# A change to a kernel

A Trainium2 kernel in raw Bass for eight cores. Each change is traced through the code before it is run; then its result is given, and at the end why.

## The inputs

From the reference program:

~~~python
kernel_name = 'mk_macaron_d1_jaxref_1024_a3c2a1'
def setup_inputs(seed: int = 0):
    np.random.seed(seed)
    _w = jnp.asarray
    def _L0_attn_setup():
        import jax, jax.numpy as jnp
        import numpy as np
        import math
        N_HEADS, D_HEAD, D_MODEL = (16, 64, 1024)
        B, S = (4, 2048)
        NEG_MASK = -100000.0
        key = jax.random.key(seed)
        ks = jax.random.split(key, 9)
        bound = math.sqrt(6.0 / (D_MODEL + D_HEAD))
        def w(k):
            return jax.random.uniform(k, (N_HEADS, D_MODEL, D_HEAD), jnp.float32, -bound, bound)
        return {'x': jax.random.normal(ks[0], (B, S, D_MODEL), jnp.float32), 'Q_w': w(ks[1]), 'Q_b': jnp.zeros((N_HEADS, D_HEAD), jnp.float32), 'K_w': w(ks[2]), 'K_b': jnp.zeros((N_HEADS, D_HEAD), jnp.float32), 'V_w': w(ks[3]), 'V_b': jnp.zeros((N_HEADS, D_HEAD), jnp.float32), 'O_w': jax.random.uniform(ks[4], (N_HEADS, D_HEAD, D_MODEL), jnp.float32, -bound, bound), 'O_b': jnp.zeros((D_MODEL,), jnp.float32)}
    _L0_attn_in = _L0_attn_setup()
    def _L0_ffn_setup():
        import jax, jax.numpy as jnp
        import numpy as np
        D_MODEL, D_FF, RANK = (1024, 4096, 256)
        B, S = (4, 4096)
        key = jax.random.key(seed)
        ks = jax.random.split(key, 7)
        return {'x': jax.random.normal(ks[0], (B, S, D_MODEL), dtype=jnp.float32), 'U1': jax.random.normal(ks[1], (D_MODEL, RANK), dtype=jnp.float32) * 0.02, 'V1': jax.random.normal(ks[2], (RANK, D_FF), dtype=jnp.float32) * 0.02, 'b1': jnp.zeros((D_FF,), dtype=jnp.float32), 'U2': jax.random.normal(ks[3], (D_FF, RANK), dtype=jnp.float32) * 0.02, 'V2': jax.random.normal(ks[4], (RANK, D_MODEL), dtype=jnp.float32) * 0.02, 'b2': jnp.zeros((D_MODEL,), dtype=jnp.float32)}
    _L0_ffn_in = _L0_ffn_setup()
    _d = {
        "L0_attn_x": _L0_attn_in["x"],
        "L0_attn_Q_w": _L0_attn_in["Q_w"],
        "L0_attn_Q_b": _L0_attn_in["Q_b"],
        "L0_attn_K_w": _L0_attn_in["K_w"],
        "L0_attn_K_b": _L0_attn_in["K_b"],
        "L0_attn_V_w": _L0_attn_in["V_w"],
        "L0_attn_V_b": _L0_attn_in["V_b"],
        "L0_attn_O_w": _L0_attn_in["O_w"],
        "L0_attn_O_b": _L0_attn_in["O_b"],
        "L0_ffn_U1": _L0_ffn_in["U1"],
        "L0_ffn_V1": _L0_ffn_in["V1"],
        "L0_ffn_b1": _L0_ffn_in["b1"],
        "L0_ffn_U2": _L0_ffn_in["U2"],
        "L0_ffn_V2": _L0_ffn_in["V2"],
        "L0_ffn_b2": _L0_ffn_in["b2"],
    }
    _x0 = _d["L0_attn_x"]
    _d["L0_attn_x"] = jax.random.normal(jax.random.fold_in(jax.random.key(seed), 1), (8, 2048, 1024), dtype=_x0.dtype)
    del _x0
    return _d
~~~

## The kernel

This version passes the check below. Parts that the changes do not touch are left out, as marked.

~~~python
import numpy as np
import ml_dtypes
import concourse.bass as bass
import concourse.mybir as mybir
from concourse.bass_utils import run_bass_kernel_spmd
F32 = mybir.dt.float32
BF16 = mybir.dt.bfloat16
AF = mybir.ActivationFunctionType
OP = mybir.AluOpType
AX = mybir.AxisListType
S = 2048
D = 1024
NM = D // 128
NP = 8
RK = 256
DF = 4096
NF = DF // 128
TC = 512
NCH = S // TC
EPS = 1e-5
KB = 1024
LAG = 3
C_B1, C_B2, C_QB, C_KB, C_OB, NCOL = 0, 32, 40, 48, 56, 64
class Signal:
    def __init__(self, name, step=1):
        self.name, self.step = name, step
        self.sem, self.n, self.value = None, 0, {}
    def begin(self, nc):
        self.sem, self.n = (nc.alloc_semaphore(self.name) if nc else None), 0
    def mark(self, key):
        self.n += self.step
        self.value[key] = self.n
        return self.sem, self.step
    def at(self, key):
        return self.sem, self.value.get(key, 0)
class Counting:
    def same(self, *args, **kw):
        return self
# ... lines 39 to 41 left out
    def __init__(self, e):
        self.e, self.seen = e, {}
    def wait_ge(self, sem, value):
        if value > self.seen.get(id(sem), 0):
            self.seen[id(sem)] = value
            self.e.wait_ge(sem, value)
def build_nc():
    nc = bass.Bass("TRN2", target_bir_lowering=False, dynamic_dma_scratch_size=2048)
    def dram(name, shape, dt=F32, kind="ExternalInput"):
        return nc.dram_tensor(name, shape, dt, kind=kind).ap()
# ... lines 52 to 70 left out
    def region(size):
        o = pos[0]
        pos[0] += size
        assert pos[0] <= 229344, pos[0]
        return o
    def at(name, shape, dt, off):
        return nc.alloc_sbuf_tensor_at(name, [128] + shape, dt, offset=off)
    R_X, R_YB, R_AT = region(64 * KB), region(32 * KB), region(32 * KB)
    R_V, R_QK, R_PT, R_W = region(24 * KB), region(24 * KB), region(8 * KB), region(16 * KB)
    R_SQ, R_RS, R_VAR = region(8 * KB), region(4 * KB), region(4 * KB)
    R_C = region(5 * KB)
    x = at("x", [NCH, NM, TC], F32, R_X)
    yb = at("yb", [NCH, NM, TC], BF16, R_YB)
    attn = at("attn", [NCH, NP, TC], BF16, R_AT)
    sq = at("sq", [NM, TC], BF16, R_SQ)
# ... lines 86 to 89 left out
    cols = at("cols", [NCOL], F32, R_C + 2 * KB)
    small = at("small", [32], F32, R_C + 2 * KB + 256)
    vbr = at("vbr", [512], F32, R_C + 3 * KB)
    ones = cbf[:, 0, :]
    blk2 = cbf[:, 1, :]
    mask = cbf[:, 2:4, :]
    epsc = small[:, 0:1]
# ... lines 97 to 100 left out
    ps = nc.alloc_psum_tensor("ps", [128, 8, 512], F32)
# ... lines 102 to 105 left out
    NST = 6
# ... lines 107 to 110 left out
    sq1 = at("sq1", [NM, TC], BF16, R_W + 8 * KB)
    mean2 = at("mean2", [TC], F32, R_V + 12 * KB)
    xc = at("xc", [2, 2, TC], F32, R_V + 14 * KB)
    V = [at(f"V{i}", [16, 2, 192], BF16, R_V + 12 * KB * i) for i in range(2)]
    QZ = [at(f"QZ{i}", [2, S], BF16, R_QK + 12 * KB * i) for i in range(2)]
    KM = [at(f"KM{i}", [S], BF16, R_QK + 12 * KB * i + 8 * KB) for i in range(2)]
    pt = at("pt", [4, 2, TC], BF16, R_PT)
    wqk = at("wqk", [2, NM, 128], BF16, R_W)
    wvb = at("wvb", [NM, 256], BF16, R_W + 4 * KB)
    wst = at("wst", [2, NM, 128], F32, R_W + 8 * KB)
    nsq_a = at("nsq_a", [4, TC], BF16, R_SQ)
    nsq_b = at("nsq_b", [4, TC], BF16, R_PT)
    LR = [at("LR0", [TC], F32, R_RS + 2 * KB), at("LR1", [TC], F32, R_VAR + 2 * KB)]
# ... lines 124 to 133 left out
    def flat(ap):
        return ap.rearrange("p a b -> p (a b)")
    def tiles(n, c):
        return (yb[:, c] if n < 3 else xb3[c % 2][:, :, :]), (sq1 if n == 1 and c else sq)
    plan = []
    def do(name, *args):
        plan.append((name,) + args)
    bank_n = [0]
    def main_bank():
        bank_n[0] += 1
        return 6 + bank_n[0] % 2
    def side_bank():
        return 6 + (bank_n[0] + 1) % 2
    def qk_units(p, which, ch, q="dve"):
        b = main_bank()
        for k in range(NM):
            do("qk", p, which, ch, k, b, q)
            yield
    def v_units(gr, kt0):
        b = main_bank()
        for u in range(8):
            do("v", gr, kt0, u, b)
            yield
    def o_units(c, m, b=None):
        b = main_bank() if b is None else b
        for k in range(NP):
            do("o", c, m, k, b)
            yield
    def norm_units(p, which, ch):
        do("norm", p, which, ch, side_bank())
        yield
    def bound_units(p):
        do("bound_out", p, side_bank())
        yield
    def mid(p, main, which):
        for u, _ in enumerate(main, 1):
            yield
            if u == 4:
                for w, ch in which:
                    yield from norm_units(p, w, ch)
    def go(units):
        for _ in units:
            pass
    extra = {}
    def put(c, s, name, *args):
        extra.setdefault(NF * c + s, []).append((name,) + args)
    def ffn_steps(n):
        g_end = NCH * NF
        for g in range(g_end + 2):
            if g < g_end:
                do("v1", n, g)
            for name, *args in extra.pop(g, []):
                if name == "go":
                    go(args[0]())
                else:
                    do(name, *args)
            if g >= 2:
                u = g - 2
                if u % NF == 1:
                    do("u2", n, u - 1)
                if u % NF:
                    do("u2", n, u)
        assert not extra
# ... lines 197 to 212 left out
    put(0, 31, "cast_v2")
    for c in range(1, NCH):
        for m in range(8):
            put(c, 3 + (3 * m) // 2, "tile", 1, c - 1, m, (7, 5, 6)[m % 3])
            if m % 2:
                put(c, 3 + (3 * m) // 2, "prep", 2, c - 1, m // 2)
        put(c, 17, "stat", 2, c - 1, 7, 5)
# ... lines 220 to 228 left out
            if i < 2:
                put(c, 26 + (3 * i) // 2, "center", c - 1, i + 2)
    put(1, 9, "keep")
    put(1, 20, "v_ones", 0)
    put(2, 20, "q_zeros", 1)
    put(3, 1, "load_qk", 0, 0)
    put(3, 1, "load_qk", 0, 1)
    put(3, 1, "load_vb", 0)
    put(3, 1, "load_cf")
    for w in range(2):
        put(3, 6 + w, "cast_qk", 0, w)
    for j in range(2):
        put(3, 14, "load_v", 0, j)
        put(3, 20, "cast_v", 0, j)
    for kt in (0, 2):
        put(3, 23, "go", lambda kt=kt: v_units(0, kt))
    for w in range(2):
        put(3, 24, "load_qk", 1, w)
    ffn_steps(1)
    do("q_zeros", 0)
    go(qk_units(0, 0, 0))
    for m in range(NM):
        do("tile", 1, 3, m, (5, 3, 4, 0, 1, 2)[m % 6])
        if m % 2:
            do("prep", 2, 3, m // 2)
    for kt in (4, 6, 8):
        go(v_units(0, kt))
    do("stat", 2, 3, 5, 3)
    for i in range(2):
        do("center", 3, i)
    do("root2")
    go(qk_units(0, 1, 0, "act"))
    go(mid(0, qk_units(0, 0, 1), [(0, 0)]))
    for i in range(4):
        do("scale", 3, i)
        if i < 2:
            do("center", 3, i + 2)
    do("v_ones", 1)
    go(mid(0, qk_units(0, 1, 1, "act"), [(1, 0)]))
    go(mid(0, qk_units(0, 0, 2), [(0, 1)]))
    go(mid(0, qk_units(0, 1, 2, "act"), [(1, 1)]))
    go(mid(0, v_units(0, 10), [(0, 2)]))
    go(mid(0, qk_units(0, 0, 3), [(1, 2)]))
    go(qk_units(0, 1, 3, "act"))
    go(mid(0, v_units(0, 12), [(0, 3)]))
    go(mid(0, v_units(0, 14), [(1, 3)]))
    do("bound", 0)
    go(bound_units(0))
    ORDER = [(0, 0), (1, 0), (0, 1), (1, 1), (2, 0), (2, 1), (3, 0), (3, 1)]
    ORDER7 = [(0, 0), (0, 1), (1, 0), (1, 1), (2, 0), (2, 1), (3, 0), (3, 1)]
    steps = []
# ... lines 280 to 283 left out
    NS = len(steps)
    pair_end = {p: max(i for i in range(NS) if steps[i][0] == p) for p in range(NP)}
    def window(p):
        gr = p // 2 + 1
# ... lines 288 to 293 left out
        def last_norm():
            yield from norms[7]
            do("bound", p + 1)
        side = dict(zip((1, 2, 4, 5, 6, 7, 8) if gr < 4 else (1, 2, 3, 4, 5, 6, 7), norms))
        after = {}
# ... lines 299 to 316 left out
        for n, main in enumerate(mains):
# ... lines 318 to 365 left out
    def pull(upto):
        nonlocal acc
        while acc < upto:
            if next(win, "end") == "end":
                return
            acc += 1
# ... lines 372 to 425 left out
    def signal(name, step=1):
        signals.append(Signal(name, step))
        return signals[-1]
    ld_cb, ld_cf, ld_cols, ld_vb = (signal("ld_" + n, 16) for n in ("cb", "cf", "cols", "vb"))
    ld_x = [[signal(f"ld_x{c}{i}", 16) for i in range(4)] for c in range(NCH)]
    ld_stg = [signal(f"ld_stg{i}", 16) for i in range(NST)]
    ld_wst = [signal(f"ld_wst{i}", 16) for i in range(2)]
    ld_wos = [signal(f"ld_wos{i}", 16) for i in range(3)]
    kept = {n: signal("kept_" + n, 16) for n in ("v1", "u2", "u1", "v2")}
    again = {n: signal("again_" + n, 16) for n in ("v1", "u2", "u1", "v2")}
    stored = signal("stored", 16)
    u1_colsum, mean_mm, square_mm, u1_mm, v1_mm, u2_mm, v2_mm = (signal(n) for n in (
        "u1_colsum", "mean_mm", "square_mm", "u1_mm", "v1_mm", "u2_mm", "v2_mm"))
    qk_mm, v_mm, norm_mm, bound_mm, s_mm, av_mm, o_mm = (signal(n) for n in (
        "qk_mm", "v_mm", "norm_mm", "bound_mm", "s_mm", "av_mm", "o_mm"))
    sq_act, mean_sq, mean_kept, root_ln, root, gelu, qm_act, k_act = (signal(n) for n in (
        "sq_act", "mean_sq", "mean_kept", "root_ln", "root", "gelu", "qm_act", "k_act"))
    bound_ln, bound_root, exped, den_ln, den_inv = (signal(n) for n in (
        "bound_ln", "bound_root", "exped", "den_ln", "den_inv"))
    u1_cast, u1_ready, v1_cast, v2_cast, b2_half = (signal(n) for n in (
        "u1_cast", "u1_ready", "v1_cast", "v2_cast", "b2_half"))
    xb_dve, sq_dve, var_dve, pb_dve, qm_dve, x_add, y_dve = (signal(n) for n in (
        "xb_dve", "sq_dve", "var_dve", "pb_dve", "qm_dve", "x_add", "y_dve"))
    x_centered, qk_dve, nsq_dve, nmax_dve, bound_dve, nbias_dve, v_dve, attn_dve, wo_dve, x_attn = (
        signal(n) for n in ("x_centered", "qk_dve", "nsq_dve", "nmax_dve", "bound_dve", "nbias_dve",
                            "v_dve", "attn_dve", "wo_dve", "x_attn"))
    eps_set, u2_cast, xb_pool, sq_pool, w_cast, ones_set, zeros_set, masked = (signal(n) for n in (
        "eps_set", "u2_cast", "xb_pool", "sq_pool", "w_cast", "ones_set", "zeros_set", "masked"))
    def xb_made(n, c, i):
        return (xb_pool if n == 2 and c == NCH - 1 else xb_dve).at((n, c, i))
    def sq_made(n, c, i):
        if (n, c) == (1, 0) or (n, c) == (2, NCH - 1):
            return sq_act.at((n, c, i))
        return (sq_dve if n == 1 else sq_pool).at((n, c, i))
    def root_made(n, c):
        if n == 1:
            return root.at((1, c - 1) if c else (1, -1))
        if n == 2:
            return root.at((1, c + 1))
        return root.at((3, c))
    def qk_made(p, which, ch):
        return (k_act if which == 1 and p == 0 else qk_dve).at((p, which, ch))
    def pt_made(i):
        return (masked if steps[i][3] >= steps[i][4] - 2 else exped).at(i)
    def sq_before(n, c):
        if n == 1:
            return (1, c - 1) if c > 1 else None
        if n == 2:
            return (2, c - 1) if c else (1, 0)
        return (3, c - 1) if c else None
    STG = [("u1", 0), ("u1", 1)] + [(k, j) for j in range(8) for k in ("v1", "u2")] + [("v2", 0), ("v2", 1)]
    SLOT = {key: n % NST for n, key in enumerate(STG)}
    STG_CAST = {"u1": u1_ready, "v1": v1_cast, "u2": u2_cast, "v2": v2_cast}
    PIECE = {("q", p): (0, wqk[:, 0]) for p in range(NP)} | {("k", p): (1, wqk[:, 1]) for p in range(NP)} | {
        ("v", gr, j): (j, wvb[:, :, 128 * j:128 * (j + 1)]) for gr in range(4) for j in range(2)}
    FFN = {1: (u1b, v1b, u2b, v2b, hb, pb, qm), 3: (u1c, v1c, u2c, v2c, hb2, pb2, qm2)}
    def tensor(e):
        w = Waiter(e)
        freed = {}
        def bank(b):
            if b in freed:
                sig, key = freed[b]
                w.wait_ge(*sig.at(key))
        def sums(n, c, b, src, sig):
            for k in range(NM):
                if sig is mean_mm:
                    w.wait_ge(*xb_made(n, c, k // 2))
                else:
                    w.wait_ge(*sq_made(n, c, k // 2))
                i = e.matmul(ps[:, b, :], ones, src[:, k, :], start=(k == 0), stop=(k == NM - 1))
            i.then_inc(*sig.mark((n, c)))
        def u1_half(n, c, m, b):
            bank(b)
            if n == 1:
                w.wait_ge(*u1_ready.at(1))
            else:
                w.wait_ge(*again["u1"].at(0))
            u1 = FFN[n][0]
            for k in range(NM):
                i = e.matmul(ps[:, b, :], u1[:, k, 128 * m:128 * (m + 1)], tiles(n, c)[0][:, k, :],
                             start=(k == 0), stop=(k == NM - 1))
            i.then_inc(*u1_mm.mark((n, c, m)))
            freed[b] = pb_dve, (n, c, m)
# ... lines 509 to 513 left out
        freed[0] = u1_ready, 1
        def first_sums(i, b, src):
            for k in (2 * i, 2 * i + 1):
                mm = e.matmul(ps[:, b, :], ones, src[:, k, :], start=(k == 0), stop=(k == NM - 1))
            return mm
# ... lines 519 to 535 left out
        freed[5], freed[6] = (mean_sq, (1, 0)), (var_dve, (1, 0))
        freed[7], freed[3] = (pb_dve, (1, 0, 0)), (pb_dve, (1, 0, 1))
        for name, *a in plan:
# ... lines 539 to 590 left out
                bank(b2)
                sums(n, c, b2, tiles(n, c)[1], square_mm)
                freed[b1], freed[b2] = (mean_kept if n == 2 else mean_sq, (n, c)), (var_dve, (n, c))
            elif name == "stat_mean":
                n, c, b = a
                bank(b)
                sums(n, c, b, tiles(n, c)[0], mean_mm)
# ... lines 598 to 615 left out
            elif name == "qk":
                p, which, ch, k, b, q = a
                if k == 0:
                    w.wait_ge(*w_cast.at(("qk"[which], p)))
                    w.wait_ge(*y_dve.at((ch, 3)))
                    bank(b)
                i = e.matmul(ps[:, b, :], wqk[:, which, k, :], yb[:, ch, k, :], start=(k == 0), stop=(k == NM - 1))
                if k == NM - 1:
                    i.then_inc(*qk_mm.mark((p, which, ch)))
                    freed[b] = (k_act if q == "act" else qk_dve), (p, which, ch)
            elif name == "norm":
                p, which, ch, b = a
                w.wait_ge(*nsq_dve.at((p, which, ch)))
# ... lines 629 to 642 left out
            elif name == "v":
                gr, kt0, u, b = a
                if u == 0:
                    w.wait_ge(*w_cast.at(("v", gr, 1)))
                    w.wait_ge(*y_dve.at((kt0 // 4, 3)))
                    bank(b)
                kt = kt0 + u // 4
                o, t = 256 * (u // 4), 128 * (kt % 4)
                for k in (2 * (u % 4), 2 * (u % 4) + 1):
                    i = e.matmul(ps[:, b, o:o + 256], yb[:, kt // 4, k, t:t + 128], wvb[:, k, :],
# ... lines 653 to 703 left out
    def scalar(e):
        w = Waiter(e)
        def mean_square(n, c):
            s = 1 if n == 2 else 0
            w.wait_ge(*mean_mm.at((n, c)))
            if n == 2:
                w.wait_ge(*y_dve.at((c - 1, 3)))
            else:
                w.wait_ge(*pb_dve.at((n, c - 1, 1)))
            e.activation(rstd[:, s, :], ps[:, MEAN_BANK[n, c], :], AF.Square).then_inc(*mean_sq.mark((n, c)))
            if n == 2:
                for key in STG[-NST:]:
                    w.wait_ge(*STG_CAST[key[0]].at(key[1]))
                w.wait_ge(*x_centered.at((c - 1, 3)))
                e.activation(mean2[:, :], ps[:, MEAN_BANK[n, c], :], AF.Copy).then_inc(*mean_kept.mark((n, c)))
        def inverse(lo, hi, key):
            e.activation(var[:, lo:hi, :], var[:, lo:hi, :], AF.Ln, bias=epsc).then_inc(*root_ln.mark(key))
            w.wait_ge(*root_ln.at(key))
            e.activation(rstd[:, lo:hi, :], var[:, lo:hi, :], AF.Exp, scale=-0.5).then_inc(*root.mark(key))
# ... lines 723 to 732 left out
        for name, *a in plan:
# ... lines 734 to 755 left out
            elif name == "prep":
                n, c, i = a
                if (n, c) == (2, NCH - 1):
                    w.wait_ge(*xb_made(n, c, i))
                    w.wait_ge(*square_mm.at(sq_before(n, c)))
                    e.activation(sq[:, 2 * i:2 * i + 2, :], yb[:, c, 2 * i:2 * i + 2, :],
                                 AF.Square).then_inc(*sq_act.mark((n, c, i)))
            elif name == "stat":
                mean_square(a[0], a[1])
            elif name == "stat_mean_sq":
                mean_square(*a)
            elif name == "break1":
# ... lines 768 to 771 left out
                if hi == 2:
                    w.wait_ge(*var_dve.at((2, c - 1)))
                inverse(lo, hi, (1, c))
            elif name == "root2":
                w.wait_ge(*var_dve.at((2, NCH - 1)))
                inverse(1, 2, (1, NCH))
            elif name == "root3":
# ... lines 779 to 784 left out
            elif name == "qk":
                p, which, ch, k, b, q = a
                if k == NM - 1 and q == "act":
                    w.wait_ge(*qk_mm.at((p, which, ch)))
                    w.wait_ge(*zeros_set.at((1, 1)))
                    e.activation(KM[1][:, TC * ch:TC * (ch + 1)], ps[:, b, :], AF.Identity,
                                 bias=cols[:, C_KB + p:C_KB + p + 1]).then_inc(*k_act.mark((p, which, ch)))
            elif name == "bound":
                p = a[0]
                w.wait_ge(*bound_dve.at((p, 2)))
# ... lines 795 to 828 left out
    def vector(e):
        w = Waiter(e)
        def cast_x(n, c, i):
            xb = tiles(n, c)[0]
            e.tensor_copy(xb[:, 2 * i:2 * i + 2, :], x[:, c, 2 * i:2 * i + 2, :]).then_inc(*xb_dve.mark((n, c, i)))
        def variance(n, c):
            s = 1 if n == 2 else 0
            w.wait_ge(*mean_sq.at((n, c)))
            w.wait_ge(*square_mm.at((n, c)))
            e.tensor_tensor(var[:, s, :], ps[:, SQUARE_BANK[n, c], :], rstd[:, s, :],
                            OP.subtract).then_inc(*var_dve.mark((n, c)))
        def scale_p(n, c, m, b):
            w.wait_ge(*u1_mm.at((n, c, m)))
            w.wait_ge(*root_made(n, c))
            if c >= 2:
                w.wait_ge(*v1_mm.at((n, NF * (c - 1) - 1)))
            elif n == 3:
                for j in range(5, 8):
                    w.wait_ge(*wo_dve.at(j))
            e.tensor_tensor(FFN[n][5][:, c % 2, m, :], ps[:, b, :], rstd[:, 0, :],
                            OP.mult).then_inc(*pb_dve.mark((n, c, m)))
# ... lines 850 to 863 left out
        def cast_v1(j):
            w.wait_ge(*ld_stg[SLOT["v1", j]].at(("v1", j)))
            e.tensor_copy(flat(v1b[:, j]), stg[:, SLOT["v1", j], :]).then_inc(*v1_cast.mark(j))
# ... lines 867 to 872 left out
        for name, *a in plan:
# ... lines 874 to 889 left out
                    e.tensor_copy(v2b[:, r, :], stg[:, SLOT["v2", r], :]).then_inc(*v2_cast.mark(r))
# ... lines 891 to 939 left out
            elif name == "scale":
                c, i = a
                w.wait_ge(*root_made(2, c))
                w.wait_ge(*mean_mm.at((2, c)))
                for j in range(4):
                    w.wait_ge(*sq_made(2, c, j))
                w.wait_ge(*x_centered.at((c, i)))
                e.tensor_tensor(yb[:, c, 2 * i:2 * i + 2, :], xc[:, i % 2],
                                rstd[:, 1:2, :].broadcast_to([128, 2, TC]), OP.mult).then_inc(*y_dve.mark((c, i)))
            elif name == "center":
                c, i = a
                w.wait_ge(*x_add.at((1, c, NM - 1)))
                w.wait_ge(*mean_kept.at((2, c)))
                w.wait_ge(*y_dve.at((c, i - 2) if i >= 2 else (c - 1, i + 2)))
                e.tensor_tensor(xc[:, i % 2], x[:, c, 2 * i:2 * i + 2, :],
                                mean2[:, :].unsqueeze(1).broadcast_to([128, 2, TC]),
                                OP.subtract).then_inc(*x_centered.mark((c, i)))
            elif name == "qk":
# ... lines 958 to 963 left out
                if q == "dve":
# ... lines 965 to 975 left out
                    else:
                        i = e.tensor_scalar(KM[s][:, csl], ps[:, b, :], cols[:, C_KB + p:C_KB + p + 1], None, OP.add)
                    i.then_inc(*qk_dve.mark((p, which, ch)))
                w.wait_ge(*qk_made(p, which, ch))
                if NSQ[p, which, ch] < 4:
                    for key in ("v1", "u2", "u1", "v2"):
                        w.wait_ge(*kept[key].at(0))
                else:
                    w.wait_ge(*norm_mm.at(NSQ_KEY[NSQ[p, which, ch] - 4]))
                if which == 0:
                    for h in range(2):
# ... lines 987 to 995 left out
                e.tensor_reduce(nmax[:, j:j + 1], ps[:, b, :], AX.X, OP.max).then_inc(*nmax_dve.mark((p, which, ch)))
            elif name == "bound":
                p = a[0]
                w.wait_ge(*nmax_dve.at((p, 1, 3)))
                e.tensor_reduce(ucol[:, 0:2], nmax.rearrange("p (a b) -> p a b", a=2), AX.X,
                                OP.max).then_inc(*bound_dve.mark((p, 0)))
                w.wait_ge(*bound_dve.at((p, 0)))
                e.scalar_tensor_tensor(ucol[:, 2:3], ucol[:, 0:1], 1e-12, ucol[:, 1:2],
# ... lines 1004 to 1047 left out
    def gpsimd(e):
        w = Waiter(e)
        def cast_u2(j):
            w.wait_ge(*ld_stg[SLOT["u2", j]].at(("u2", j)))
            e.tensor_copy(flat(u2b[:, 4 * j:4 * j + 4, :]), stg[:, SLOT["u2", j], :]).then_inc(*u2_cast.mark(j))
        def cast_weight(key):
            slot, dst = PIECE[key]
            e.tensor_copy(dst, wst[:, slot]).then_inc(*w_cast.mark(key))
        e.memset(epsc, EPS).then_inc(*eps_set.mark(0))
        cast_u2(0)
        for name, *a in plan:
            if name == "cast_w":
                cast_u2(a[0])
            elif name == "prep":
# ... lines 1062 to 1068 left out
                elif n > 1:
# ... lines 1070 to 1072 left out
                    else:
                        for key in NSQ_KEY[-4:]:
                            w.wait_ge(*norm_mm.at(key))
                    e.tensor_tensor(sqn[:, 2 * i:2 * i + 2, :], t, t, OP.mult).then_inc(*sq_pool.mark((n, c, i)))
            elif name == "v_ones":
                for key in STG[-NST:]:
                    w.wait_ge(*STG_CAST[key[0]].at(key[1]))
                if a[0] == 1:
                    w.wait_ge(*y_dve.at((NCH - 1, 3)))
                e.memset(V[a[0]][:, :, :, 64:128], 1.0).then_inc(*ones_set.mark(a[0]))
            elif name == "q_zeros":
                s = a[0]
                if s == 0:
                    w.wait_ge(*u2_mm.at((1, NCH * NF - 1)))
                    w.wait_ge(*gelu.at((1, NCH * NF - 1)))
                    w.wait_ge(*w_cast.at(("v", 0, 1)))
                w.wait_ge(*sq_pool.at((2, s and 1 or 2, 3)))
                for h in range(2):
                    if h:
                        w.wait_ge(*zeros_set.at((s, 0)))
                    e.memset(QZ[s][64 - 64 * h:128 - 64 * h, h, :], 0.0).then_inc(*zeros_set.mark((s, h)))
                w.wait_ge(*zeros_set.at((s, 1)))
            elif name == "cast_qk":
                p, which = a
                key = ("qk"[which], p)
                w.wait_ge(*ld_wst[which].at(key))
                if p:
                    w.wait_ge(*qk_mm.at((p - 1, which, NCH - 1)))
                cast_weight(key)
            elif name == "cast_v":
                gr, j = a
                w.wait_ge(*ld_wst[j].at(("v", gr, j)))
                if gr:
                    w.wait_ge(*v_mm.at((gr - 1, 14)))
                cast_weight(("v", gr, j))
# ... lines 1108 to 1115 left out
    def sync(e):
        w = Waiter(e)
        staged = []
        stood = {}
        def load_x(c, i):
            e.dma_start(x[:, c, 2 * i:2 * i + 2, :], d_x[c, :, 2 * i:2 * i + 2, :]).then_inc(*ld_x[c][i].mark(0))
        def stage(key, src):
            n = len(staged)
            if n >= NST:
                was = STG[n - NST]
                w.wait_ge(*STG_CAST[was[0]].at(was[1]))
            assert STG[n] == key
            staged.append(key)
            e.dma_start(stg[:, n % NST, :], src).then_inc(*ld_stg[n % NST].mark(key))
        def load_w(j):
            stage(("v1", j), flat(d_v1[j]))
            stage(("u2", j), flat(d_u2[j]))
        def load_weight(key, src):
            slot = PIECE[key][0]
            if slot in stood:
                w.wait_ge(*w_cast.at(stood[slot]))
            else:
                w.wait_ge(*square_mm.at((1, NCH - 1)))
            stood[slot] = key
            e.dma_start(wst[:, slot], src).then_inc(*ld_wst[slot].mark(key))
        def load_wo(m):
            if m >= 3:
                w.wait_ge(*wo_dve.at(m - 3))
            w.wait_ge(*av_mm.at(pair_end[5]))
            e.dma_start(wos[:, m % 3], d_wo[m]).then_inc(*ld_wos[m % 3].mark(m))
# ... lines 1146 to 1210 left out
                e.dma_start(d_out[c, :, m, :], x[:, c, m, :]).then_inc(*stored.mark((c, m)))
        w.wait_ge(*stored.at((NCH - 1, NM - 1)))
    MEAN_BANK, SQUARE_BANK = {(1, 0): 5}, {(1, 0): 6}
    NSQ, NSQ_KEY = {}, []
    UNIT = {it: (p, c, h) for p, c, h, r, n, it in steps}
    for name, *a in plan:
        if name == "stat":
            MEAN_BANK[a[0], a[1]], SQUARE_BANK[a[0], a[1]] = a[2], a[3]
        elif name == "stat_mean":
            MEAN_BANK[a[0], a[1]] = a[2]
        elif name == "stat_square":
            SQUARE_BANK[a[0], a[1]] = a[2]
        elif name == "qk" and a[3] == NM - 1:
            NSQ[tuple(a[:3])] = len(NSQ_KEY)
            NSQ_KEY.append(tuple(a[:3]))
    for program in (sync, tensor, scalar, vector, gpsimd):
        program(Counting())
    for s in signals:
        s.begin(nc)
# ... lines 1230 to 1239 left out
    def proj(w):
        w = w.transpose(1, 0, 2).reshape(NM, 128, NP, 128)
        return np.ascontiguousarray(w.transpose(2, 1, 0, 3))
    cols = np.zeros((128, NCOL), np.float32)
# ... lines 1244 to 1257 left out
        u1=c(f("ffn_U1").reshape(2, 4, 128, RK).transpose(0, 2, 1, 3)),
        v1=c(f("ffn_V1").reshape(2, 128, 8, 512).transpose(2, 1, 0, 3)),
        u2=c(f("ffn_U2").reshape(8, 4, 128, RK).transpose(0, 2, 1, 3)),
        v2=c(f("ffn_V2").reshape(2, 128, D)),
        wq=proj(f("attn_Q_w")), wk=proj(f("attn_K_w")), wv=proj(f("attn_V_w")),
        wo=c(f("attn_O_w").reshape(NP, 128, NM, 128).transpose(2, 1, 0, 3)),
        cols=cols, vb=c(f("attn_V_b").reshape(1, D)),
        cbf=cbf.astype(ml_dtypes.bfloat16), cf=cf)
    return [dict(common, x=c(x[b].reshape(NCH, TC, NM, 128).transpose(0, 3, 2, 1))) for b in range(8)]
def kernel(**inputs):
    in_maps = host_inputs(inputs)
    nc = build_nc()
    res = run_bass_kernel_spmd(nc, in_maps, core_ids=list(range(8)))
    out = np.empty((8, S, D), np.float32)
    for b in range(8):
        out[b] = res.results[b]["out"].transpose(0, 3, 2, 1).reshape(S, D)
    return out
~~~

## The check

Each version is built for the chip and then run in the instruction-level simulator with its race detector on. The run must end, and the outputs must be finite and agree with the reference within bounds. A version can fail by a data race, a semaphore race, a deadlock, NaN or inf, wrong values, a read of memory that it has not written, or a refusal by the build. The simulator fills memory that was never written with NaN and refuses most reads of bytes that still belong to an earlier tile.

## Change 1, to the kernel above

~~~diff
--- before.py
+++ after.py
@@ -1,3 +1,4 @@
+from itertools import islice
 import numpy as np
 import ml_dtypes
 import concourse.bass as bass
@@ -111,6 +112,8 @@
     sq1 = at("sq1", [NM, TC], BF16, R_W + 8 * KB)
     mean2 = at("mean2", [TC], F32, R_V + 12 * KB)
     xc = at("xc", [2, 2, TC], F32, R_V + 14 * KB)
+    xcl = at("xcl", [2, 2, TC], F32, R_W + 8 * KB)
+    wst0 = at("wst0", [3, NM, 128], F32, R_V)
     V = [at(f"V{i}", [16, 2, 192], BF16, R_V + 12 * KB * i) for i in range(2)]
     QZ = [at(f"QZ{i}", [2, S], BF16, R_QK + 12 * KB * i) for i in range(2)]
     KM = [at(f"KM{i}", [S], BF16, R_QK + 12 * KB * i + 8 * KB) for i in range(2)]
@@ -144,13 +147,13 @@
         return 6 + bank_n[0] % 2
     def side_bank():
         return 6 + (bank_n[0] + 1) % 2
-    def qk_units(p, which, ch, q="dve"):
-        b = main_bank()
+    def qk_units(p, which, ch, q="dve", b=None):
+        b = main_bank() if b is None else b
         for k in range(NM):
             do("qk", p, which, ch, k, b, q)
             yield
-    def v_units(gr, kt0):
-        b = main_bank()
+    def v_units(gr, kt0, b=None):
+        b = main_bank() if b is None else b
         for u in range(8):
             do("v", gr, kt0, u, b)
             yield
@@ -165,14 +168,8 @@
     def bound_units(p):
         do("bound_out", p, side_bank())
         yield
-    def mid(p, main, which):
-        for u, _ in enumerate(main, 1):
-            yield
-            if u == 4:
-                for w, ch in which:
-                    yield from norm_units(p, w, ch)
-    def go(units):
-        for _ in units:
+    def go(units, n=None):
+        for _ in islice(units, n):
             pass
     extra = {}
     def put(c, s, name, *args):
@@ -184,7 +181,7 @@
                 do("v1", n, g)
             for name, *args in extra.pop(g, []):
                 if name == "go":
-                    go(args[0]())
+                    go(*args)
                 else:
                     do(name, *args)
             if g >= 2:
@@ -213,7 +210,7 @@
     put(0, 31, "cast_v2")
     for c in range(1, NCH):
         for m in range(8):
-            put(c, 3 + (3 * m) // 2, "tile", 1, c - 1, m, (7, 5, 6)[m % 3])
+            put(c, 3 + (3 * m) // 2, "tile", 1, c - 1, m, (7, 5, 6)[m % 3] if c < NCH - 1 else (7, 5)[m % 2])
             if m % 2:
                 put(c, 3 + (3 * m) // 2, "prep", 2, c - 1, m // 2)
         put(c, 17, "stat", 2, c - 1, 7, 5)
@@ -229,51 +226,80 @@
             if i < 2:
                 put(c, 26 + (3 * i) // 2, "center", c - 1, i + 2)
     put(1, 9, "keep")
-    put(1, 20, "v_ones", 0)
+    put(1, 20, "load_vb", 0)
+    put(1, 20, "load_cf")
+    for w in range(2):
+        put(1, 20, "load_qk", 0, w)
+        put(2, 1 + w, "cast_qk", 0, w)
+    for j in range(2):
+        put(1, 20, "load_v", 0, j)
+        put(2, 6 + 3 * j, "cast_v", 0, j)
+    put(2, 14, "v_ones", 0)
     put(2, 20, "q_zeros", 1)
-    put(3, 1, "load_qk", 0, 0)
-    put(3, 1, "load_qk", 0, 1)
-    put(3, 1, "load_vb", 0)
-    put(3, 1, "load_cf")
-    for w in range(2):
-        put(3, 6 + w, "cast_qk", 0, w)
-    for j in range(2):
-        put(3, 14, "load_v", 0, j)
-        put(3, 20, "cast_v", 0, j)
-    for kt in (0, 2):
-        put(3, 23, "go", lambda kt=kt: v_units(0, kt))
-    for w in range(2):
-        put(3, 24, "load_qk", 1, w)
+    def fill(s, n, units, each=2):
+        for k in range(n):
+            put(3, s + k, "go", units, each)
+    fill(1, 4, v_units(0, 0, 6))
+    fill(6, 4, v_units(0, 2, 6))
+    fill(11, 4, qk_units(0, 0, 0, b=6))
+    fill(16, 4, qk_units(0, 1, 0, b=6))
+    put(3, 20, "norm", 0, 0, 0, 5)
+    fill(21, 4, qk_units(0, 0, 1, b=7))
+    put(3, 24, "norm", 0, 1, 0, 5)
+    fill(25, 4, qk_units(0, 1, 1, b=6))
+    put(3, 29, "norm", 0, 0, 1, 5)
+    v4 = v_units(0, 4, 7)
+    fill(32, 1, v4, 4)
+    fill(33, 1, v4, 3)
     ffn_steps(1)
-    do("q_zeros", 0)
-    go(qk_units(0, 0, 0))
+    k2, v6, v8 = qk_units(0, 1, 2, "act", 6), v_units(0, 6, 5), v_units(0, 8, 7)
+    do("warm")
+    go(v4)
+    go(k2, 4)
     for m in range(NM):
-        do("tile", 1, 3, m, (5, 3, 4, 0, 1, 2)[m % 6])
+        do("tile", 1, 3, m, (3, 4, 0)[m % 3])
         if m % 2:
             do("prep", 2, 3, m // 2)
-    for kt in (4, 6, 8):
-        go(v_units(0, kt))
-    do("stat", 2, 3, 5, 3)
-    for i in range(2):
+        if m == 1:
+            go(k2)
+    do("norm", 0, 1, 1, 7)
+    go(v6, 2)
+    for i in range(4):
+        do("last_sum", i, 1, 2)
+        if i < 3:
+            go(v6, 2)
+    do("stat_mean_sq", 2, 3)
+    do("stat_var", 2, 3)
+    for i in range(4):
         do("center", 3, i)
     do("root2")
-    go(qk_units(0, 1, 0, "act"))
-    go(mid(0, qk_units(0, 0, 1), [(0, 0)]))
     for i in range(4):
         do("scale", 3, i)
-        if i < 2:
-            do("center", 3, i + 2)
+    go(v6)
+    go(v8)
+    go(qk_units(0, 0, 2, "act", 6))
+    v10 = v_units(0, 10, 3)
+    q3, k3 = qk_units(0, 0, 3, "act", 4), qk_units(0, 1, 3, "dve", 0)
+    for i in range(4):
+        go(v10, 2)
+        go(q3, 2)
+        go(k3, 2)
+        if i == 0:
+            do("norm", 0, 1, 2, 1)
+        elif i == 2:
+            do("norm", 0, 0, 2, 2)
+    do("q_zeros", 0)
     do("v_ones", 1)
-    go(mid(0, qk_units(0, 1, 1, "act"), [(1, 0)]))
-    go(mid(0, qk_units(0, 0, 2), [(0, 1)]))
-    go(mid(0, qk_units(0, 1, 2, "act"), [(1, 1)]))
-    go(mid(0, v_units(0, 10), [(0, 2)]))
-    go(mid(0, qk_units(0, 0, 3), [(1, 2)]))
-    go(qk_units(0, 1, 3, "act"))
-    go(mid(0, v_units(0, 12), [(0, 3)]))
-    go(mid(0, v_units(0, 14), [(1, 3)]))
+    for w in range(2):
+        do("load_qk", 1, w)
+    go(v_units(0, 12, 6))
+    do("norm", 0, 1, 3, 5)
+    v14 = v_units(0, 14, 7)
+    go(v14, 4)
+    do("norm", 0, 0, 3, 1)
     do("bound", 0)
-    go(bound_units(0))
+    go(v14)
+    do("bound_out", 0, 6)
     ORDER = [(0, 0), (1, 0), (0, 1), (1, 1), (2, 0), (2, 1), (3, 0), (3, 1)]
     ORDER7 = [(0, 0), (0, 1), (1, 0), (1, 1), (2, 0), (2, 1), (3, 0), (3, 1)]
     steps = []
@@ -430,6 +456,7 @@
     ld_x = [[signal(f"ld_x{c}{i}", 16) for i in range(4)] for c in range(NCH)]
     ld_stg = [signal(f"ld_stg{i}", 16) for i in range(NST)]
     ld_wst = [signal(f"ld_wst{i}", 16) for i in range(2)]
+    ld_wst0 = [signal(f"ld_wst0{i}", 16) for i in range(3)]
     ld_wos = [signal(f"ld_wos{i}", 16) for i in range(3)]
     kept = {n: signal("kept_" + n, 16) for n in ("v1", "u2", "u1", "v2")}
     again = {n: signal("again_" + n, 16) for n in ("v1", "u2", "u1", "v2")}
@@ -438,8 +465,8 @@
         "u1_colsum", "mean_mm", "square_mm", "u1_mm", "v1_mm", "u2_mm", "v2_mm"))
     qk_mm, v_mm, norm_mm, bound_mm, s_mm, av_mm, o_mm = (signal(n) for n in (
         "qk_mm", "v_mm", "norm_mm", "bound_mm", "s_mm", "av_mm", "o_mm"))
-    sq_act, mean_sq, mean_kept, root_ln, root, gelu, qm_act, k_act = (signal(n) for n in (
-        "sq_act", "mean_sq", "mean_kept", "root_ln", "root", "gelu", "qm_act", "k_act"))
+    sq_act, mean_sq, mean_kept, root_ln, root, gelu, qm_act, qk_act = (signal(n) for n in (
+        "sq_act", "mean_sq", "mean_kept", "root_ln", "root", "gelu", "qm_act", "qk_act"))
     bound_ln, bound_root, exped, den_ln, den_inv = (signal(n) for n in (
         "bound_ln", "bound_root", "exped", "den_ln", "den_inv"))
     u1_cast, u1_ready, v1_cast, v2_cast, b2_half = (signal(n) for n in (
@@ -449,8 +476,8 @@
     x_centered, qk_dve, nsq_dve, nmax_dve, bound_dve, nbias_dve, v_dve, attn_dve, wo_dve, x_attn = (
         signal(n) for n in ("x_centered", "qk_dve", "nsq_dve", "nmax_dve", "bound_dve", "nbias_dve",
                             "v_dve", "attn_dve", "wo_dve", "x_attn"))
-    eps_set, u2_cast, xb_pool, sq_pool, w_cast, ones_set, zeros_set, masked = (signal(n) for n in (
-        "eps_set", "u2_cast", "xb_pool", "sq_pool", "w_cast", "ones_set", "zeros_set", "masked"))
+    eps_set, u2_cast, xb_pool, sq_pool, w_cast, ones_set, zeros_set, masked, x_centered_pool = (signal(n) for n in (
+        "eps_set", "u2_cast", "xb_pool", "sq_pool", "w_cast", "ones_set", "zeros_set", "masked", "x_centered_pool"))
     def xb_made(n, c, i):
         return (xb_pool if n == 2 and c == NCH - 1 else xb_dve).at((n, c, i))
     def sq_made(n, c, i):
@@ -464,7 +491,11 @@
             return root.at((1, c + 1))
         return root.at((3, c))
     def qk_made(p, which, ch):
-        return (k_act if which == 1 and p == 0 else qk_dve).at((p, which, ch))
+        return (qk_act if BY_ACT[p, which, ch] else qk_dve).at((p, which, ch))
+    def centered(c, i):
+        if c == NCH - 1 and i >= 2:
+            return x_centered_pool.at((c, i)), xcl[:, i - 2]
+        return x_centered.at((c, i)), xc[:, i % 2]
     def pt_made(i):
         return (masked if steps[i][3] >= steps[i][4] - 2 else exped).at(i)
     def sq_before(n, c):
@@ -478,6 +509,11 @@
     STG_CAST = {"u1": u1_ready, "v1": v1_cast, "u2": u2_cast, "v2": v2_cast}
     PIECE = {("q", p): (0, wqk[:, 0]) for p in range(NP)} | {("k", p): (1, wqk[:, 1]) for p in range(NP)} | {
         ("v", gr, j): (j, wvb[:, :, 128 * j:128 * (j + 1)]) for gr in range(4) for j in range(2)}
+    EARLY = {("q", 0): 0, ("k", 0): 1, ("v", 0, 0): 2, ("v", 0, 1): 0}
+    def staged_weight(key):
+        if key in EARLY:
+            return wst0[:, EARLY[key]], ld_wst0[EARLY[key]]
+        return wst[:, PIECE[key][0]], ld_wst[PIECE[key][0]]
     FFN = {1: (u1b, v1b, u2b, v2b, hb, pb, qm), 3: (u1c, v1c, u2c, v2c, hb2, pb2, qm2)}
     def tensor(e):
         w = Waiter(e)
@@ -591,6 +627,23 @@
                 bank(b2)
                 sums(n, c, b2, tiles(n, c)[1], square_mm)
                 freed[b1], freed[b2] = (mean_kept if n == 2 else mean_sq, (n, c)), (var_dve, (n, c))
+            elif name == "last_sum":
+                i, b1, b2 = a
+                key = 2, NCH - 1
+                if i == 0:
+                    bank(b1)
+                    bank(b2)
+                w.wait_ge(*xb_made(*key, i))
+                for k in (2 * i, 2 * i + 1):
+                    mm = e.matmul(ps[:, b1, :], ones, yb[:, NCH - 1, k, :], start=(k == 0), stop=(k == NM - 1))
+                if i == 3:
+                    mm.then_inc(*mean_mm.mark(key))
+                w.wait_ge(*sq_made(*key, i))
+                for k in (2 * i, 2 * i + 1):
+                    mm = e.matmul(ps[:, b2, :], ones, sq[:, k, :], start=(k == 0), stop=(k == NM - 1))
+                if i == 3:
+                    mm.then_inc(*square_mm.mark(key))
+                    freed[b1], freed[b2] = (mean_kept, key), (var_dve, key)
             elif name == "stat_mean":
                 n, c, b = a
                 bank(b)
@@ -617,12 +670,12 @@
                 p, which, ch, k, b, q = a
                 if k == 0:
                     w.wait_ge(*w_cast.at(("qk"[which], p)))
-                    w.wait_ge(*y_dve.at((ch, 3)))
                     bank(b)
+                w.wait_ge(*y_dve.at((ch, k // 2)))
                 i = e.matmul(ps[:, b, :], wqk[:, which, k, :], yb[:, ch, k, :], start=(k == 0), stop=(k == NM - 1))
                 if k == NM - 1:
                     i.then_inc(*qk_mm.mark((p, which, ch)))
-                    freed[b] = (k_act if q == "act" else qk_dve), (p, which, ch)
+                    freed[b] = (qk_act if q == "act" else qk_dve), (p, which, ch)
             elif name == "norm":
                 p, which, ch, b = a
                 w.wait_ge(*nsq_dve.at((p, which, ch)))
@@ -644,8 +697,8 @@
                 gr, kt0, u, b = a
                 if u == 0:
                     w.wait_ge(*w_cast.at(("v", gr, 1)))
-                    w.wait_ge(*y_dve.at((kt0 // 4, 3)))
                     bank(b)
+                w.wait_ge(*y_dve.at((kt0 // 4, u % 4)))
                 kt = kt0 + u // 4
                 o, t = 256 * (u // 4), 128 * (kt % 4)
                 for k in (2 * (u % 4), 2 * (u % 4) + 1):
@@ -756,9 +809,9 @@
             elif name == "prep":
                 n, c, i = a
                 if (n, c) == (2, NCH - 1):
-                    w.wait_ge(*xb_made(n, c, i))
+                    w.wait_ge(*x_add.at((1, c, 2 * i + 1)))
                     w.wait_ge(*square_mm.at(sq_before(n, c)))
-                    e.activation(sq[:, 2 * i:2 * i + 2, :], yb[:, c, 2 * i:2 * i + 2, :],
+                    e.activation(sq[:, 2 * i:2 * i + 2, :], x[:, c, 2 * i:2 * i + 2, :],
                                  AF.Square).then_inc(*sq_act.mark((n, c, i)))
             elif name == "stat":
                 mean_square(a[0], a[1])
@@ -772,6 +825,8 @@
                 if hi == 2:
                     w.wait_ge(*var_dve.at((2, c - 1)))
                 inverse(lo, hi, (1, c))
+            elif name == "warm":
+                e.activation(small[:, 25:26], epsc, AF.Ln)
             elif name == "root2":
                 w.wait_ge(*var_dve.at((2, NCH - 1)))
                 inverse(1, 2, (1, NCH))
@@ -787,8 +842,15 @@
                 if k == NM - 1 and q == "act":
                     w.wait_ge(*qk_mm.at((p, which, ch)))
                     w.wait_ge(*zeros_set.at((1, 1)))
-                    e.activation(KM[1][:, TC * ch:TC * (ch + 1)], ps[:, b, :], AF.Identity,
-                                 bias=cols[:, C_KB + p:C_KB + p + 1]).then_inc(*k_act.mark((p, which, ch)))
+                    csl = slice(TC * ch, TC * (ch + 1))
+                    if which == 0:
+                        for h in range(2):
+                            r = slice(64 * h, 64 * h + 64)
+                            i = e.activation(QZ[1][r, h, csl], ps[r, b, :], AF.Identity,
+                                             bias=cols[r, C_QB + p:C_QB + p + 1])
+                    else:
+                        i = e.activation(KM[1][:, csl], ps[:, b, :], AF.Identity, bias=cols[:, C_KB + p:C_KB + p + 1])
+                    i.then_inc(*qk_act.mark((p, which, ch)))
             elif name == "bound":
                 p = a[0]
                 w.wait_ge(*bound_dve.at((p, 2)))
@@ -943,11 +1005,14 @@
                 w.wait_ge(*mean_mm.at((2, c)))
                 for j in range(4):
                     w.wait_ge(*sq_made(2, c, j))
-                w.wait_ge(*x_centered.at((c, i)))
-                e.tensor_tensor(yb[:, c, 2 * i:2 * i + 2, :], xc[:, i % 2],
+                made, pair = centered(c, i)
+                w.wait_ge(*made)
+                e.tensor_tensor(yb[:, c, 2 * i:2 * i + 2, :], pair,
                                 rstd[:, 1:2, :].broadcast_to([128, 2, TC]), OP.mult).then_inc(*y_dve.mark((c, i)))
             elif name == "center":
                 c, i = a
+                if c == NCH - 1 and i >= 2:
+                    continue
                 w.wait_ge(*x_add.at((1, c, NM - 1)))
                 w.wait_ge(*mean_kept.at((2, c)))
                 w.wait_ge(*y_dve.at((c, i - 2) if i >= 2 else (c - 1, i + 2)))
@@ -978,8 +1043,8 @@
                     i.then_inc(*qk_dve.mark((p, which, ch)))
                 w.wait_ge(*qk_made(p, which, ch))
                 if NSQ[p, which, ch] < 4:
-                    for key in ("v1", "u2", "u1", "v2"):
-                        w.wait_ge(*kept[key].at(0))
+                    w.wait_ge(*kept["u1"].at(0))
+                    w.wait_ge(*u1_mm.at((1, NCH - 1, 1)))
                 else:
                     w.wait_ge(*norm_mm.at(NSQ_KEY[NSQ[p, which, ch] - 4]))
                 if which == 0:
@@ -996,7 +1061,8 @@
                 e.tensor_reduce(nmax[:, j:j + 1], ps[:, b, :], AX.X, OP.max).then_inc(*nmax_dve.mark((p, which, ch)))
             elif name == "bound":
                 p = a[0]
-                w.wait_ge(*nmax_dve.at((p, 1, 3)))
+                for which in range(2):
+                    w.wait_ge(*nmax_dve.at((p, which, 3)))
                 e.tensor_reduce(ucol[:, 0:2], nmax.rearrange("p (a b) -> p a b", a=2), AX.X,
                                 OP.max).then_inc(*bound_dve.mark((p, 0)))
                 w.wait_ge(*bound_dve.at((p, 0)))
@@ -1051,8 +1117,7 @@
             w.wait_ge(*ld_stg[SLOT["u2", j]].at(("u2", j)))
             e.tensor_copy(flat(u2b[:, 4 * j:4 * j + 4, :]), stg[:, SLOT["u2", j], :]).then_inc(*u2_cast.mark(j))
         def cast_weight(key):
-            slot, dst = PIECE[key]
-            e.tensor_copy(dst, wst[:, slot]).then_inc(*w_cast.mark(key))
+            e.tensor_copy(PIECE[key][1], staged_weight(key)[0]).then_inc(*w_cast.mark(key))
         e.memset(epsc, EPS).then_inc(*eps_set.mark(0))
         cast_u2(0)
         for name, *a in plan:
@@ -1074,10 +1139,19 @@
                         for key in NSQ_KEY[-4:]:
                             w.wait_ge(*norm_mm.at(key))
                     e.tensor_tensor(sqn[:, 2 * i:2 * i + 2, :], t, t, OP.mult).then_inc(*sq_pool.mark((n, c, i)))
+            elif name == "center":
+                c, i = a
+                if c == NCH - 1 and i >= 2:
+                    w.wait_ge(*x_add.at((1, c, NM - 1)))
+                    w.wait_ge(*mean_kept.at((2, c)))
+                    w.wait_ge(*square_mm.at((1, NCH - 1)))
+                    e.tensor_tensor(xcl[:, i - 2], x[:, c, 2 * i:2 * i + 2, :],
+                                    mean2[:, :].unsqueeze(1).broadcast_to([128, 2, TC]),
+                                    OP.subtract).then_inc(*x_centered_pool.mark((c, i)))
             elif name == "v_ones":
-                for key in STG[-NST:]:
-                    w.wait_ge(*STG_CAST[key[0]].at(key[1]))
-                if a[0] == 1:
+                if a[0] == 0:
+                    w.wait_ge(*w_cast.at(("v", 0, 1)))
+                else:
                     w.wait_ge(*y_dve.at((NCH - 1, 3)))
                 e.memset(V[a[0]][:, :, :, 64:128], 1.0).then_inc(*ones_set.mark(a[0]))
             elif name == "q_zeros":
@@ -1085,8 +1159,10 @@
                 if s == 0:
                     w.wait_ge(*u2_mm.at((1, NCH * NF - 1)))
                     w.wait_ge(*gelu.at((1, NCH * NF - 1)))
-                    w.wait_ge(*w_cast.at(("v", 0, 1)))
-                w.wait_ge(*sq_pool.at((2, s and 1 or 2, 3)))
+                    w.wait_ge(*v2_mm.at((1, NCH - 1, NM - 1)))
+                    w.wait_ge(*x_centered_pool.at((NCH - 1, 3)))
+                else:
+                    w.wait_ge(*ones_set.at(0))
                 for h in range(2):
                     if h:
                         w.wait_ge(*zeros_set.at((s, 0)))
@@ -1095,13 +1171,13 @@
             elif name == "cast_qk":
                 p, which = a
                 key = ("qk"[which], p)
-                w.wait_ge(*ld_wst[which].at(key))
+                w.wait_ge(*staged_weight(key)[1].at(key))
                 if p:
                     w.wait_ge(*qk_mm.at((p - 1, which, NCH - 1)))
                 cast_weight(key)
             elif name == "cast_v":
                 gr, j = a
-                w.wait_ge(*ld_wst[j].at(("v", gr, j)))
+                w.wait_ge(*staged_weight(("v", gr, j))[1].at(("v", gr, j)))
                 if gr:
                     w.wait_ge(*v_mm.at((gr - 1, 14)))
                 cast_weight(("v", gr, j))
@@ -1131,13 +1207,16 @@
             stage(("v1", j), flat(d_v1[j]))
             stage(("u2", j), flat(d_u2[j]))
         def load_weight(key, src):
-            slot = PIECE[key][0]
-            if slot in stood:
-                w.wait_ge(*w_cast.at(stood[slot]))
+            dst, loaded = staged_weight(key)
+            if loaded in stood:
+                w.wait_ge(*w_cast.at(stood[loaded]))
+            elif key in EARLY:
+                for was in STG[-NST:]:
+                    w.wait_ge(*STG_CAST[was[0]].at(was[1]))
             else:
-                w.wait_ge(*square_mm.at((1, NCH - 1)))
-            stood[slot] = key
-            e.dma_start(wst[:, slot], src).then_inc(*ld_wst[slot].mark(key))
+                w.wait_ge(*y_dve.at((NCH - 1, 3)))
+            stood[loaded] = key
+            e.dma_start(dst, src).then_inc(*loaded.mark(key))
         def load_wo(m):
             if m >= 3:
                 w.wait_ge(*wo_dve.at(m - 3))
@@ -1211,18 +1290,21 @@
                 e.dma_start(d_out[c, :, m, :], x[:, c, m, :]).then_inc(*stored.mark((c, m)))
         w.wait_ge(*stored.at((NCH - 1, NM - 1)))
     MEAN_BANK, SQUARE_BANK = {(1, 0): 5}, {(1, 0): 6}
-    NSQ, NSQ_KEY = {}, []
+    NSQ, NSQ_KEY, BY_ACT = {}, [], {}
     UNIT = {it: (p, c, h) for p, c, h, r, n, it in steps}
     for name, *a in plan:
         if name == "stat":
             MEAN_BANK[a[0], a[1]], SQUARE_BANK[a[0], a[1]] = a[2], a[3]
         elif name == "stat_mean":
             MEAN_BANK[a[0], a[1]] = a[2]
+        elif name == "last_sum":
+            MEAN_BANK[2, NCH - 1], SQUARE_BANK[2, NCH - 1] = a[1], a[2]
         elif name == "stat_square":
             SQUARE_BANK[a[0], a[1]] = a[2]
         elif name == "qk" and a[3] == NM - 1:
             NSQ[tuple(a[:3])] = len(NSQ_KEY)
             NSQ_KEY.append(tuple(a[:3]))
+            BY_ACT[tuple(a[:3])] = a[5] == "act"
     for program in (sync, tensor, scalar, vector, gpsimd):
         program(Counting())
     for s in signals:
~~~

### Trace

1. Hunks in order.
 - `islice` import. New tensors `xcl` (8 KiB at R_W+8K) and `wst0` (12 KiB at R_V).
 - `qk_units`/`v_units` take a bank, `mid` goes, and `go` takes a count.
 - Chunk-3 tile banks become 7,5. Weight loads move to (1,20), casts to (2,1..9). Fills use banks 6 and 7 in chunk 3.
 - Tail: `warm`, `last_sum` on banks 1,2, tiles on 3,4,0, explicit norm banks.
 - Signals `ld_wst0`, `qk_act`, `x_centered_pool`; helpers `centered`, `staged_weight`.
 - Tensor: `last_sum`, per-k `y_dve` waits. Scalar: squares from `x`, q by ACT. Vector: centers 2,3 of the last chunk skipped, NSQ and bound waits changed. Pool: center, v_ones, q_zeros, casts. Sync: `load_weight`. Tables: `BY_ACT`.

2. Space. The regions sum to 64+32+32+24+24+8+16+8+4+4+5 = 221 KiB = 226304, below 229344, and no region is added. `wst0` is 3·8·128·4 = 12288 bytes, R_V+0..12K, ending where `mean2` starts. It coincides with V[0]. `xcl` is 2·2·512·4 = 8 KiB, coinciding with `wst` and `sq1`.

3. Does `wst0` overwrite live staging? The EARLY branch waits on `STG_CAST` for `STG[-6:]`, that is v1 6, u2 6, v1 7, u2 7, v2 0 and v2 1. Those are the last users of all six slots; earlier users were waited for by `stage`. `cast_v2` sits at (0,31), before (1,20). The read side closes too.

4. Slot 0 of `wst0` serves both ("q",0) and ("v",0,1). Loads at (1,20) run q0, k0, v00, v01. The fourth finds `loaded in stood` and waits `w_cast.at(("q",0))`, so the bytes are not overwritten early. Could that block? The cast is at (2,1), later in the plan, so sync stalls from (1,20) until then. Before it the gpsimd work needs only chunk-1 progress; q0's load was already issued. `keep` is at (1,9), ahead of the stall. Whether sync has some other item between those positions lies in left-out lines; no printed line shows one.

5. V[0] against `wst0`. `v_ones(0)` at (2,14) waits `w_cast.at(("v",0,1))`. Marks go q0=1, k0=2, v00=3, v01=4, all by gpsimd, so value 4 covers every reader of `wst0`. Vector's V evacuation follows v matmuls, which wait the same cast at `u == 0`. Both writers are ordered after the last read.

6. `wst` and `xcl`. Loads of ("q",1) and ("k",1) no longer find a `stood` entry and wait `y_dve.at((3,3))`. Scales run i=0..3 on vector, so that value covers the reads of `xcl[:,0]` and `xcl[:,1]`. The gpsimd writes wait `square_mm.at((1,3))`, the last read of `sq1`. Nothing uses `wst` before then, since all four first pieces are EARLY. `xcl` is written by gpsimd under `x_centered_pool`, and `centered` returns the matching signal and `xcl[:, i - 2]`.

7. Does any other consumer still expect `x_centered` (3,2) or (3,3)? `at` would give 0 and the wait would vanish. `mean_square` uses (c-1,3) with c at most 3, hence (2,3), which vector marks. `center` waits `y_dve` (2,2) and (2,3) for c=3. V[1] covers `mean2` and `xc`: `v_ones(1)` waits `y_dve` (3,3), after both centers have been consumed.

8. Generators. `put(3, s+k, "go", units, each)` is unpacked as `go(units, each)`; four calls of two yield eight units. v4: 4 at g=128, 3 at g=129, then `go(v4)` takes the last. The loop is `range(g_end + 2)` = 0..129, so `assert not extra` holds for these. k2 takes 4 and then, at m=1, the other 4. v6 takes 2+2+2+2 = 8, so the later `go(v6)` is empty. v10, q3, k3 take 2 each for four trips.

9. Banks in chunk 3. Tiles run 7 at 3, 5 at 4, 7 at 6, up to 5 at 13; bank 6 carries v0 (1–4), v2 (6–9), q0 (11–14), k0 (16–19). `stat` at 17 takes 7 and 5. Norm at 20 takes 5; q1 takes 7 at 21–24. k1 takes 6, and norms 5. Each group closes before the next on its bank, and `bank(b)` waits for its evacuation. No two open groups share a bank here.

10. Tail banks. v6 is open in 5 while tiles use 3,4,0, k2 uses 6, `last_sum` 1 and 2, and norm (1,1) 7. v10 in 3, q3 in 4, k3 in 0 are interleaved, with norms in 1 and 2. The freed entries for 1 and 2 are `mean_kept` and `var_dve`. `mean_kept` follows the Square that also reads bank 1 on ScalarE, whose queue the Trainium skill's PSUM page calls strict FIFO. The two sums have their own banks, so interleaved `start` flags cannot clear one another's bits.

11. `last_sum` waits `xb_made` and `sq_made` for each i, and marks mean and square on i=3. The table loop reads `a[1], a[2]` as 1 and 2, matching the matmuls. `stat_mean_sq` calls `mean_square(2,3)`, which waits `y_dve` (2,3) before reusing `rstd[:,1]`. The vector handler of `stat_var` is left out.

12. Square from `x`: waits `x_add.at((1,3,2i+1))`, which on vector's FIFO covers m=2i also, and `square_mm` (2,2) for reuse of `sq`. An fp32 input and bf16 SBUF output are legal for ScalarE. Values differ only by rounding.

13. Norm order. Completed qk order is q0,k0,q1,k1,k2,q2,q3,k3. NSQ 4..7 wait norms q0,k0,q1,k1. Norm k1 is planned after k2's last unit; k2 needs norm q0 only, at (3,20). q3 and k3 need norms q1 and k1, both earlier. So no cycle. Norm completion ends with (0,3), and `bound` now waits both `(p, which, 3)` values, which matches the new last mark.

14. First NSQ writes now happen in chunk 3. They wait `kept["u1"]` and `u1_mm` (1,3,1). The exact `nsq` lines and the placement of the FFN tensors are left out. The narrowed wait fits `u1b` under `nsq_b`; no printed line contradicts it.

15. ACT q evacuation: h=0 on partitions 0–63, h=1 on 64–127, input and output starts equal, bias sliced to the same `r`. The increment sits on the second activation, and strict FIFO covers the first. It waits `zeros_set` (1,1), the last of the chained memsets. `qk_made` selects by `BY_ACT`; NSQ reads follow it. The freed signal uses `q` in the same way.

16. `q_zeros(0)` waits u2, gelu, v2 and `x_centered_pool` (3,3). That last needs `x_add` (1,3,7), so the final FFN tile has been consumed. `q_zeros(1)` drops `sq_pool` for `ones_set(0)`; its position (2,20) is unchanged.

17. `warm` writes `small[:, 25:26]` from `epsc`, which earlier `inverse` calls on ScalarE already read. Ln(1e-5) is finite. Which columns the other views of `small` take is left out. Loading vb and cf earlier targets R_C, whose views are partly left out.

18. Weighing. No printed line gives a fault. The riskiest new access is the DMA of ("v",0,1) into `wst0` slot 0, closed against its reader by `w.wait_ge(*w_cast.at(stood[loaded]))`; the reuse of R_W+8K by `wst` after `xcl` is closed by `w.wait_ge(*y_dve.at((NCH - 1, 3)))`. Residual risk is in hidden overlaps of the earlier casts and KM[1] writes with FFN tensors, which would give a data race. The forecast is a pass.

Verdict before the run: it passes the check (chance of passing: 72 in 100).

### Result

The version passed the check. It also gave the right result on a Trainium2 chip.

## Why change 1 passed

A near version failed with a data race:

~~~text
RaceCondition: Single-core race (core 0)
READ(small_52) without proper synchronization with prior op WRITE(small_52) which is DVE instruction #171, but this READ is only synchronized with DVE instructions through #170.
Prior Instruction I-8256 : DVE TensorReduce out=[dt.float32@small_52_set+12:[[32, 128], [1, 1]]] in=[dt.float32@ps_set+512:[[4096, 128], [1, 512]]] op=AluOpType.max axis=AxisListType.X  update:S[nmax_dve]++1
Current Instruction I-8258 : DVE TensorReduce out=[dt.float32@small_52_set+17:[[32, 128], [1, 2]]] in=[dt.float32@small_52_set+9:[[32, 128], [4, 2], [1, 4]]] op=AluOpType.max axis=AxisListType.X  update:S[bound_dve]++1
~~~

From that version to this one:

~~~diff
--- before.py
+++ after.py
@@ -1062,5 +1062,6 @@
             elif name == "bound":
                 p = a[0]
-                w.wait_ge(*nmax_dve.at((p, 1, 3)))
+                for which in range(2):
+                    w.wait_ge(*nmax_dve.at((p, which, 3)))
                 e.tensor_reduce(ucol[:, 0:2], nmax.rearrange("p (a b) -> p a b", a=2), AX.X,
                                 OP.max).then_inc(*bound_dve.mark((p, 0)))
~~~

The easiest place to break was the "bound" reduce on VectorE. It reads all eight `nmax` columns, while the tail now plans `do("norm", 0, 1, 3, 5)` before `do("norm", 0, 0, 3, 1)`. Marks of `nmax_dve` follow that order, so the value for `(0, 1, 3)` no longer covers the write for `(0, 0, 3)`. Before the change the order was the reverse, `(0, 3)` with `v_units(0, 12)` and `(1, 3)` with `v_units(0, 14)`, and that order protected the single wait.

The near version kept the single wait. Its message names the pair: I-8256 writes `small_52_set+12` from `ps_set+512`, and I-8258 reads eight columns from `+9`. Offset 12 is the fourth column of the first half, so `(0, 0, 3)`; 512 is bank 1, the bank of that norm. The reader is synchronized through #170 while the write is #171.

The loop `for which in range(2):` with `w.wait_ge(*nmax_dve.at((p, which, 3)))` waits for both. The rule comes from the message and from the Trainium skill's VectorE page: on VectorE a read after a write, with no explicit drain between them, still needs a semaphore. What a chip does with the near version is not run.

The trace in hindsight. The forecast was right. Step 13 decided it: "Norm completion ends with (0,3)", so `bound` must wait for both values; the message's bank 1 and column 12 agree. Step 10 was false in one point that did no harm: `v6` is not open while the tiles, `k2` and norm (1,1) run, since its first unit comes with `go(v6, 2)` after `do("norm", 0, 1, 1, 7)`; of the groups listed there only `last_sum` runs while `v6` is open.

Recounted: 221 KiB is 226304 bytes; `wst0` is 12288; g=128 and 129 lie inside `range(g_end + 2)`; chunk-3 tiles fall at steps 3 to 13.

Steps 4, 11, 14 and 17 rested partly on left-out lines: sync's order, the vector side of `stat_var`, the `nsq` tiles, the views of `small`. The pass settles those doubts for the checker, and the correct chip run found no wrong result from them.

To carry over. When a change reorders instructions that mark one counting semaphore, recheck each wait that relied on one key being the last mark: a reader of all the columns that relies on that semaphore alone must wait for the mark that now comes last, even on the same engine.
